# A change to a kernel

A Trainium2 kernel in Tile. Each change is traced through the code before it is run; then its result is given, and at the end why.

## The inputs

From the reference program:

~~~python
kernel_name = 'mk_seq_preln_d1_jaxref_r8_71c02e'
~~~

The reference program's inputs, by name, type and shape:

~~~text
L0_attn_x: float32 [2, 1024, 256]
L0_attn_q_kernel: float32 [256, 256]
L0_attn_k_kernel: float32 [256, 64]
L0_attn_v_kernel: float32 [256, 64]
L0_attn_out_kernel: float32 [256, 256]
L0_ffn_gate_w: float32 [60, 256]
L0_ffn_shared_gate_w: float32 [1, 256]
L0_ffn_w13: float32 [60, 352, 256]
L0_ffn_w2: float32 [60, 256, 176]
L0_ffn_se_gate_up_w: float32 [1408, 256]
L0_ffn_se_down_w: float32 [256, 704]
~~~

## The kernel

This version passes the check below. Parts that the changes do not touch are left out, as marked.

~~~python
from contextlib import ExitStack
import concourse.bass as bass
import concourse.tile as tile
from concourse import mybir
from concourse.masks import make_identity
from concourse._compat import with_exitstack
F32 = mybir.dt.float32
BF16 = mybir.dt.bfloat16
I32 = mybir.dt.int32
AF = mybir.ActivationFunctionType
ALU = mybir.AluOpType
AX = mybir.AxisListType
PSUM = bass.MemoryType.PSUM
P = 128
B, T, C = 2, 1024, 256
NT = B * T // P
TPB = T // P
NH, NKV, H = 16, 4, 16
G = NH // NKV
CC = C // P
QB = 512
NQ = T // QB
E, I = 60, 176
ISH = 704
NC2 = -(-ISH // P)
TOPK = 4
IB = I - P
W1C = 2 * P + 64 + IB
LN_EPS = 1e-5
RMS_EPS = 1e-6
FB = 512
RB = 4
CAPS = [208, 208, 208, 200, 192, 186, 182, 178, 176, 174, 172, 170, 168, 166, 164, 162, 160, 158]
CAPS += [156, 154, 154, 152, 150, 148, 146, 146, 144, 142, 142, 140, 140, 138, 138, 136, 136, 134]
CAPS += [128] * 24
CAP = max(CAPS)
SP = CAP // 2
ES = NT * P
OB = -(-(ES - min(CAPS)) // P)
SLT, TOK = C, C + TOPK
def first_of(cap):
    return -(-cap // 16) * 8
XA = 4
WA = 8
XR = C + 16
NEWTON = 3
PACE = mybir.DependencyInfo(mybir.DependencyClass.Sync, mybir.DependencyReason.SCHED_ONLY)
NONE = 1e6
# ... lines 49 to 65 left out
):
# ... lines 67 to 69 left out
    def pool(name, bufs, side="left", space=None):
        kw = {"side": side} if space is None else {"space": space}
        s = ExitStack()
        return s.enter_context(tc.tile_pool(name=name, bufs=bufs, reuse_waits="tile", **kw)), s
    const = ctx.enter_context(tc.tile_pool(name="const", bufs=1, side="left"))
    small = ctx.enter_context(tc.tile_pool(name="small", bufs=4, side="left"))
    wpool = ctx.enter_context(tc.tile_pool(name="wpool", bufs=WA, side="left"))
    acc = const.tile([P, NT, C], F32, name="acc")
    ident = const.tile([P, P], F32, name="ident")
    wgate_sb = const.tile([P, CC, E + 1], F32, name="wgate_sb")
    dram = ctx.enter_context(tc.tile_pool(name="dram", bufs=1, space=bass.MemoryType.DRAM))
    xg = dram.tile([E * ES + 2 * P, XR], F32, name="xg")
    yt = dram.tile([TOPK * NT * P, C], F32, name="yt")
    def row_stats(src, mv, i):
        st = small.tile([P, nc.vector.BN_STATS_DIM], F32, tag="st", name=f"st{i}")
        nc.vector.bn_stats(st, src)
        nc.vector.bn_aggr(mv, st)
    def rsqrt_of(dst, v):
        dims = list(v.shape)
        kind = "".join(str(n) for n in dims[1:])
        y = small.tile(dims, F32, tag=f"rs_y{kind}", name="rs_y")
        t = small.tile(dims, F32, tag=f"rs_t{kind}", name="rs_t")
# ... lines 92 to 100 left out
    share = const.tile([P, P], F32, name="share")
    nc.gpsimd.memset(share, 1.0 / C)
    tables = const.tile([P, 1], F32, name="tables")
    nc.scalar.activation(tables, share[:, 0:1], AF.Exp)
    make_identity(nc, ident)
    ends_of, ends_s = pool("ends", 1, "right")
    att, att_s = pool("att", 1, "right")
    pj, pj_s = pool("pj", 2, "right")
    xT_sb = pj.tile([P, CC, NT * P], F32, name="xT_sb", bufs=1)
    wqkv_sb = pj.tile([P, CC, NH * H + 2 * NKV * H], F32, name="wqkv_sb", bufs=1)
# ... lines 111 to 115 left out
    rope_sb = pj.tile([P, TPB, 2 * H], F32, name="rope_sb", bufs=1)
    nc.scalar.dma_start(rope_sb, rope)
    odd_sb = const.tile([P, 1], I32, name="odd_sb")
    nc.sync.dma_start(odd_sb, odd)
    wout_sb = ends_of.tile([P, G // 2, C], F32, name="wout_sb")
    nc.sync.dma_start(wout_sb, wout)
    nc.sync.dma_start(wgate_sb, wgate.rearrange("(c p) n -> p c n", p=P))
    tri_sb = const.tile([P, P + 2 * E], F32, name="tri_sb")
    nc.sync.dma_start(tri_sb, tri)
    room_sb = const.tile([E, 1], F32, name="room_sb")
# ... lines 126 to 131 left out
    kpad = [pj.tile([P, RB, H + NKV * 2 * H], F32, name=f"kpad{i}", bufs=1) for i in range(2)]
    vaug = att.tile([P, NT, NKV, 3 * H], F32, name="vaug")
# ... lines 134 to 136 left out
    void = pj.tile([SP, 2, XR], F32, name="void", bufs=1)
# ... lines 138 to 140 left out
        rows = xg[e * ES : e * ES + CAP, :].rearrange("(t p) c -> p t c", p=SP)
        nc.sync.dma_start(rows, void)
    zero = pj.tile([P, 2, C], F32, name="zero", bufs=1)
    nc.gpsimd.memset(zero, 0.0)
    for i in range(TOPK * NT // 2):
        rows = yt[2 * i * P : 2 * (i + 1) * P, :].rearrange("(t p) c -> p t c", p=P)
        nc.sync.dma_start(rows, zero)
    base = const.tile([P, E], F32, name="base")
    slotid = const.tile([P, E, 2], F32, name="slotid")
    keyrow = const.tile([P, E], F32, name="keyrow")
    keycol = const.tile([E, 1], F32, name="keycol")
    down = const.tile([E, E], F32, name="down")
    expno = const.tile([E, P], F32, name="expno")
    rankno = const.tile([E, 1], F32, name="rankno")
    slot1 = const.tile([P, 1], F32, name="slot1")
    rowno = const.tile([P, OB], F32, name="rowno")
    kplace = const.tile([P, TOPK], F32, name="kplace")
    tokno = const.tile([P, NT], F32, name="tokno")
# ... lines 159 to 177 left out
    tri_b = const.tile([P, P], BF16, name="tri_b")
    nc.gpsimd.tensor_copy(tri_b, tri_sb[:, 0:P])
    ones_b = const.tile([P, P], BF16, name="ones_b")
    nc.gpsimd.memset(ones_b, 1.0)
    ones_f = const.tile([E, P], F32, name="ones_f")
    nc.gpsimd.memset(ones_f, 1.0)
    pad = const.tile([P, RB, 8 - TOPK], F32, name="pad")
    for f in range(8 - TOPK):
        nc.gpsimd.memset(pad[:, :, f : f + 1], -1.0 - f)
    took = const.tile([P, NT, E], BF16, name="took")
    before = const.tile([P, NT + 1, E], BF16, name="before")
    nc.gpsimd.memset(before[:, 0, :], 0.0)
    mv2 = const.tile([P, NT, 2], F32, name="mv2")
    rstd2 = const.tile([P, NT], F32, name="rstd2")
    sg = const.tile([P, NT], F32, name="sg")
    wk = const.tile([P, NT, TOPK], F32, name="wk")
    cnt = const.tile([P, E], F32, name="cnt")
    nblk = const.tile([1, E + 1], I32, name="nblk")
    over = const.tile([P, E], F32, name="over")
    cap0 = const.tile([1, E], I32, name="cap0")
    start = const.tile([P, E], F32, name="start")
    byrank = const.tile([1, E], I32, name="byrank")
    mv = const.tile([P, NT, 2], F32, name="mv")
    ss = const.tile([P, 3, NT], F32, name="ss")
    rqk = const.tile([P, 3, NT], F32, name="rqk")
    qk0, qk0_s = pool("qk0", 1, "left")
    qT = [(qk0, att)[b].tile([P, G // 2, T], F32, name=f"qT{b}") for b in range(B)]
    kT = [(qk0, att)[b].tile([P, 2, T], F32, name=f"kT{b}") for b in range(B)]
# ... lines 206 to 208 left out
    def bank(n, name):
        return ps_misc.tile([P, n], F32, tag="misc", name=name)
    def any_bank(n, name):
        return ps_sc.tile([P, 2 * QB], F32, tag="sc", name=name)[:, 0:n]
    def warm(n):
        to = bank(P, "warm")
        for _ in range(n):
            nc.tensor.matmul(to, lhsT=ident, rhs=ident, start=True, stop=True)
    def center(a, b):
        mean = any_bank(b - a, f"wmean{a}")
        for c in range(CC):
            nc.tensor.matmul(
                mean, lhsT=share, rhs=wqkv_sb[:, c, a:b], start=c == 0, stop=c == CC - 1
            )
        nc.vector.tensor_tensor(
            wqkv_sb[:, :, a:b],
            wqkv_sb[:, :, a:b],
            mean[:, None, :].to_broadcast([P, CC, b - a]),
            ALU.subtract,
        )
    HH = H // 2
    TURNS = ((0, HH, H), (HH, 0, H + HH))
    def project_to(to, i, c0, n):
        for c in range(CC):
            nc.tensor.matmul(
                to,
                lhsT=xT_sb[:, c, i * P : (i + 1) * P],
                rhs=wqkv_sb[:, c, c0 : c0 + n],
                start=c == 0,
                stop=c == CC - 1,
            )
    def variance(tiles):
        for i in tiles:
            row_stats(acc[:, i, :], mv[:, i, :], i)
        of = slice(tiles[0], tiles[-1] + 1)
        nc.vector.tensor_scalar_add(ss[:, 2, of], mv[:, of, 1], LN_EPS)
    def norm(tiles, a, n):
        of = slice(tiles[0], tiles[-1] + 1)
        v = small.tile([P, 3, RB], F32, tag="ms", name=f"ms{tiles[0]}_{a}")[:, 0:n]
        for s in range(n):
            if a + s == 2:
                nc.vector.tensor_copy(v[:, s], ss[:, 2, of])
            else:
                nc.vector.scalar_tensor_tensor(
                    v[:, s],
                    ss[:, 2, of],
                    (RMS_EPS, H * RMS_EPS)[a + s],
                    ss[:, a + s, of],
                    ALU.mult,
                    ALU.add,
                )
        rsqrt_of(rqk[:, a : a + n, of], v)
    def rope_of(tiles):
        return rope_sb[:, tiles[0] % TPB : tiles[0] % TPB + len(tiles), :]
    def key_tiles(n):
        kv = pj.tile([P, RB, 2, NKV, H], F32, tag="kv", bufs=1, name=f"kv{n}")
        k1 = pj.tile([P, RB, NKV, H], F32, tag="k1", bufs=1, name=f"k1_{n}")
        k2 = pj.tile([P, RB, NKV, H], F32, tag="k2", bufs=1, name=f"k2_{n}")
        return kv, k1, k2
    def turn_keys(tiles, uk, k1, k2):
        pos = rope_of(tiles)
        nc.vector.tensor_tensor(
            k1, uk, pos[:, :, None, 0:H].to_broadcast([P, RB, NKV, H]), ALU.mult
        )
        for to, fr, s0 in TURNS:
            nc.vector.tensor_tensor(
                k2[:, :, :, to : to + HH],
                uk[:, :, :, fr : fr + HH],
                pos[:, :, None, s0 : s0 + HH].to_broadcast([P, RB, NKV, HH]),
                ALU.mult,
            )
        pad = kpad[tiles[0] // RB % 2][:, :, H:].rearrange("p t (g w) -> p t g w", g=NKV)
        nc.vector.tensor_add(pad[:, :, :, 0:H], k1, k2)
    def values(tiles, kv):
        for k, i in enumerate(tiles):
            nc.vector.tensor_scalar_mul(
                vaug[:, i].rearrange("p g (w h) -> p g w h", w=3)[:, :, 0:3:2, :],
                kv[:, k, 1][:, :, None, :].to_broadcast([P, NKV, 2, H]),
                rqk[:, 2, i : i + 1],
            )
    def keys(tiles, jj, bank, copy):
        tp = bank(RB * P, f"ktp{tiles[0]}_{jj}").rearrange("p (t n) -> p t n", t=RB)
        for k in range(RB):
            nc.tensor.transpose(
                tp[:, k, :], kpad[tiles[0] // RB % 2][:, k, H - H * jj :][:, 0:P], ident
            )
        c0 = tiles[0] % TPB * P
        copy(
            kT[tiles[0] // TPB][:, jj, c0 : c0 + RB * P], tp.rearrange("p t n -> p (t n)")
        )
    def queries(i, n, q, bank, copy):
        tp = bank(n * (G // 2) * P, f"qtp{i}").rearrange("p (j t n) -> p j t n", j=G // 2, t=n)
        for t in range(n):
            for jp in range(G // 2):
                nc.tensor.transpose(tp[:, jp, t, :], q[:, t, jp * P : (jp + 1) * P], ident)
        c0 = i % TPB * P
        copy(
            qT[i // TPB][:, :, c0 : c0 + n * P], tp.rearrange("p j t n -> p j (t n)")
        )
    def heads(u):
        return u.rearrange("p t (n h) -> p t n h", h=H)
    def project_first():
        tiles = range(RB)
        pos = rope_of(tiles)
        two = [P, 2, NH, H]
        pq = {}
        for k in range(0, RB, 2):
            pq[k] = any_bank(2 * NH * H, f"pq{k}").rearrange("p (t n) -> p t n", t=2)
            for t in range(2):
                project_to(pq[k][:, t], k + t, 0, NH * H)
        variance(tiles)
        t2 = pj.tile([P, RB, NH * H], F32, tag="t2", bufs=1, name="t2_0")
        for k in range(0, RB, 2):
            for t in range(2):
                sq = pj.tile([P, NH * H], F32, tag="sq", bufs=1, name=f"sq{k + t}")
                nc.scalar.activation(
                    sq,
                    pq[k][:, t],
                    AF.Square,
                    scale=(NH * H) ** -0.5,
                    accum_out=ss[:, 0, k + t : k + t + 1],
                )
            of_k = pos[:, k : k + 2]
            q1 = pj.tile([P, 2, NH * H], F32, tag="q1", name=f"q1_{k}")
            nc.vector.tensor_tensor(
                heads(q1), heads(pq[k]), of_k[:, :, None, 0:H].to_broadcast(two), ALU.mult
            )
            for to, fr, s0 in TURNS:
                nc.vector.tensor_tensor(
                    heads(t2[:, k : k + 2])[:, :, :, to : to + HH],
                    heads(pq[k])[:, :, :, fr : fr + HH],
                    of_k[:, :, None, s0 : s0 + HH].to_broadcast([P, 2, NH, HH]),
                    ALU.mult,
                )
            (nc.vector if k else nc.gpsimd).tensor_tensor(
                t2[:, k : k + 2], q1, t2[:, k : k + 2], ALU.add
            )
        pk = any_bank(RB * 2 * NKV * H, "pk0").rearrange("p (t n) -> p t n", t=RB)
        for k in tiles:
            project_to(pk[:, k], k, NH * H, 2 * NKV * H)
        kv, k1, k2 = key_tiles(0)
        nc.scalar.copy(kv.rearrange("p t w g h -> p t (w g h)"), pk)
        for k in tiles:
            sq = pj.tile([P, NKV * H], F32, tag="sqk1", bufs=1, name=f"sqk{k}")
            nc.scalar.activation(
                sq,
                kv[:, k, 0].rearrange("p g h -> p (g h)"),
                AF.Square,
                scale=NKV**-0.5,
                accum_out=ss[:, 1, k : k + 1],
            )
        warm(11)
        turn_keys(tiles, kv[:, :, 0], k1, k2)
        keys(tiles, 0, any_bank, nc.scalar.copy)
        keys(tiles, 1, any_bank, nc.scalar.copy)
        warm(7)
        norm(tiles, 0, 3)
        for k in tiles:
            r = rqk[:, 0, k : k + 1]
            if k < 2:
                nc.vector.tensor_scalar_mul(t2[:, k], t2[:, k], r)
            else:
                nc.scalar.activation(t2[:, k], t2[:, k], AF.Copy, scale=r)
        for k in tiles:
            queries(k, 1, t2[:, k : k + 1], any_bank, (nc.vector.tensor_copy, nc.scalar.copy)[k % 2])
        values(tiles, kv)
    def project(tiles):
        copy = nc.vector.tensor_copy
        set_ = tiles[0] // RB
        of = slice(tiles[0], tiles[-1] + 1)
        b = tiles[0] // TPB
        if b == 1:
            for k in range(0, RB, 2):
                variance(tiles[k : k + 2])
                yield
        pk = bank(RB * 2 * NKV * H, f"pk{set_}").rearrange("p (t n) -> p t n", t=RB)
        for k, i in enumerate(tiles):
            project_to(pk[:, k], i, NH * H, 2 * NKV * H)
        kv, k1, k2 = key_tiles(set_)
        copy(kv.rearrange("p t w g h -> p t (w g h)"), pk)
        uk = kv[:, :, 0]
        of_k = uk.rearrange("p t g h -> p t (g h)")
        def square_keys():
            sq = pj.tile([P, RB, NKV * H], F32, tag="sqk", bufs=1, name=f"sqk{set_}")
            nc.vector.scalar_tensor_tensor(sq, of_k, 1.0 / NKV, of_k, ALU.mult, ALU.mult)
            nc.vector.tensor_reduce(ss[:, 1, of], sq, AX.X, ALU.add)
        if b == 0:
            turn_keys(tiles, uk, k1, k2)
            square_keys()
            variance(tiles)
        else:
# ... lines 400 to 402 left out
            yield
            values(tiles, kv)
            nc.vector.tensor_tensor(
                of_k, of_k, rqk[:, 1, of, None].to_broadcast([P, RB, NKV * H]), ALU.mult
            )
            yield
            turn_keys(tiles, uk, k1, k2)
        yield
        for jj in range(2):
            keys(tiles, jj, bank, copy)
            if b == 0 and jj == 0:
                norm(tiles, 1, 2)
                values(tiles, kv)
            yield
        u = pj.tile([P, RB, NH * H], F32, tag="u", bufs=1, name=f"u{set_}")
        t2 = pj.tile([P, RB, NH * H], F32, tag="t2", bufs=1, name=f"t2_{set_}")
        pos = rope_of(tiles)
        for k in range(0, RB, 2):
            pq = bank(2 * NH * H, f"pq{tiles[k]}").rearrange("p (t n) -> p t n", t=2)
            for t in range(2):
                project_to(pq[:, t], tiles[k + t], 0, NH * H)
            copy(u[:, k : k + 2], pq)
            for t in (k, k + 1):
                sq = pj.tile([P, NH * H], F32, tag="sq", bufs=1, name=f"sq{tiles[t]}")
                nc.vector.scalar_tensor_tensor(
                    sq,
                    u[:, t],
                    1.0 / (NH * H),
                    u[:, t],
                    ALU.mult,
                    ALU.mult,
                    accum_out=ss[:, 0, tiles[t] : tiles[t] + 1],
                )
            for to, fr, s0 in TURNS:
                for t in (k, k + 1):
                    nc.gpsimd.tensor_tensor(
                        heads(t2[:, t : t + 1])[:, 0, :, to : to + HH],
                        heads(u[:, t : t + 1])[:, 0, :, fr : fr + HH],
                        pos[:, t, None, s0 : s0 + HH].to_broadcast([P, NH, HH]),
                        ALU.mult,
                    )
# ... lines 444 to 446 left out
        for k in range(0, RB, 2):
            for t in (k, k + 1):
                i = tiles[t]
                rq = rqk[:, 0, i : i + 1]
                q1 = pj.tile([P, 2, NH * H], F32, tag="q1", name=f"q1_{i}")[:, 0]
                q1 = q1.rearrange("p (n h) -> p n h", h=H)
                nc.vector.scalar_tensor_tensor(
                    q1,
                    heads(u[:, t : t + 1])[:, 0],
                    rq,
                    pos[:, t, None, 0:H].to_broadcast([P, NH, H]),
                    ALU.mult,
                    ALU.mult,
# ... lines 460 to 464 left out
            yield
            queries(tiles[k], 2, t2[:, k : k + 2], bank, copy)
            yield
    def scores(b, qb, jp, jj, s):
        t0, s0 = qb * QB, s * P
        scs = []
        for half in range(2):
            sc = ps_sc.tile([P, 2, QB], F32, tag="sc", name="sc")
            scs.append(sc)
            for gg in range(2):
                r = 32 * (2 * half + gg)
                nc.tensor.matmul(
                    sc[:, gg, :],
                    lhsT=kT[b][r : r + 32, jj, s0 : s0 + P],
                    rhs=qT[b][r : r + 32, jp, t0 : t0 + QB],
                    start=True,
                    stop=True,
                )
        es = []
        exps.clear()
        i = b * TPB + s
        for sc in scs:
            ex = att.tile([P, 2, QB], F32, tag="ex", bufs=4, name="ex")
            exps.append(
                nc.scalar.activation(ex, sc, AF.Exp, scale=rqk[:, 1, i : i + 1] if b == 0 else 1.0)
            )
            es.append(ex)
        return es
    SWAP = [(m + H) % 32 for m in range(32)]
    slow = []
    later = []
    exps = []
    weighs = []
    num = den = None
    def group_end(av, encT, jp, jj):
        nonlocal num, den
        if jj == 0:
            num = ends_of.tile([P, QB], F32, tag="num", bufs=2, name="num")
            den = ends_of.tile([P, QB], F32, tag="den", bufs=2, name="den")
            nc.vector.tensor_copy(num, av)
            slow.append(lambda d=den, n=num: nc.vector.stream_shuffle(d, n, SWAP))
            return
        while slow:
            slow.pop(0)()
        n, d = num, den
        den2 = ends_of.tile([P, QB], F32, tag="den2", bufs=1, name="den2")
        nc.vector.copy_predicated(n, odd_sb.to_broadcast([P, QB]), av)
        nc.vector.stream_shuffle(den2, av, SWAP)
        slow.append(lambda: nc.vector.copy_predicated(d, odd_sb.to_broadcast([P, QB]), den2))
        for c in range(0, QB, P):
            slow.append(lambda c=c: nc.vector.reciprocal(d[:, c : c + P], d[:, c : c + P]))
            if c // P % 2:
                h = slice(c - P, c + P)
                slow.append(lambda h=h: nc.vector.tensor_mul(encT[:, jp, h], n[:, h], d[:, h]))
    def out_step(i, t, encT):
        def step():
            po = bank(2 * C, f"po{i}").rearrange("p (t c) -> p t c", t=2)
            for k in range(2):
                for jp in range(G // 2):
                    nc.tensor.matmul(
                        po[:, k, :],
                        lhsT=encT[:, jp, (t + k) * P : (t + k + 1) * P],
                        rhs=wout_sb[:, jp, :],
                        start=jp == 0,
                        stop=jp == G // 2 - 1,
                    )
            nc.vector.tensor_add(acc[:, i : i + 2, :], po, acc[:, i : i + 2, :])
        return step
    scatters = []
    def route(n, tiles, gap, copy):
        nt = len(tiles)
        of_n = slice(tiles[0], tiles[-1] + 1)
        def rtile(tag, width, bufs=2):
            return rw.tile([P, RB, width], F32, tag=tag, bufs=bufs, name=f"{tag}{n}")[:, 0:nt, :]
        for k, i in enumerate(tiles):
            row_stats(acc[:, i, :], mv2[:, i, :], i)
            if k % 2:
                yield
        v = small.tile([P, nt], F32, tag="var2", name=f"var2_{n}")
# ... lines 544 to 546 left out
        for i in tiles:
# ... lines 548 to 554 left out
            )
        nc.gpsimd.tensor_copy(xs[:, of_n, TOK], tokno[:, of_n])
        yield
        if nt < RB:
            yield
        lg = rtile("lg", E + 1)
        for k in range(0, nt, 2):
            tp = bank(2 * CC * P, f"tp2_{tiles[k]}").rearrange("p (c t n) -> p c t n", c=CC, t=2)
            for t in range(2):
                for c in range(CC):
# ... lines 565 to 583 left out
        nmx = small.tile([P, RB], F32, tag="nmx", name=f"nmx{n}")[:, 0:nt]
# ... lines 585 to 594 left out
        sm = small.tile([P, RB], F32, tag="sm", name=f"sm{n}")[:, 0:nt]
# ... lines 596 to 640 left out
        def send(t, k, behind_of):
            i = tiles[t]
            at_ = const.tile([P, 1], I32, name=f"idx{i}_{k}")
            a = nc.vector.scalar_tensor_tensor(
                at_, a4[:, t, k : k + 1], -1.0, none[:, t, k : k + 1], ALU.add, ALU.add
            )
            if behind_of is not None:
                tc.add_manual_dep(a.ins, behind_of.ins.name, PACE, reason="scatters by turns")
            s = nc.gpsimd.indirect_dma_start(
                out=xg[:, :],
                out_offset=bass.IndirectOffsetOnAxis(ap=at_, axis=0),
                in_=xs[:, i, :],
                in_offset=None,
                bounds_check=E * ES - 1,
                oob_is_err=False,
            )
            if scatters:
                tc.declare_no_dep(s.ins, group="scatter", reason="rows of their own")
            tc.add_to_no_dep_group("scatter", s.ins)
            scatters.append(s)
# ... lines 661 to 663 left out
        def weigh(t, i):
            hit = rw.tile([P, E], F32, tag="hit", name=f"hit{n}")
            for k in range(TOPK):
                nc.vector.scalar_tensor_tensor(
                    hit,
                    slot[:, t, :],
                    at[:, t, k : k + 1],
                    cw[:, t, :],
                    ALU.is_equal,
                    ALU.mult,
                    accum_out=wk[:, i, k : k + 1],
                )
# ... lines 676 to 678 left out
    def count(bank):
# ... lines 680 to 695 left out
        ahead_of = rk.tile([E, E], F32, name="ahead_of")
        nc.vector.tensor_scalar(ahead_of, keyrow[0:E, :], keycol, 1.0, ALU.is_lt, ALU.mult)
        behind_it = rk.tile([E, 1], F32, name="behind_it")
        nc.vector.tensor_reduce(behind_it, ahead_of, AX.X, ALU.add)
        has = rk.tile([E, E], F32, name="has")
        nc.vector.tensor_scalar(has, down, behind_it, 1.0, ALU.is_equal, ALU.mult)
        key["ahead_of"], key["has"] = ahead_of, has
    def ranks(bank):
# ... lines 704 to 709 left out
        rank = rk.tile([P, E], F32, name="rank")
# ... lines 711 to 714 left out
        has_room = rk.tile([E, E], F32, name="has_room")
# ... lines 716 to 720 left out
        caps = rk.tile([P, E], F32, name="caps")
# ... lines 722 to 726 left out
        more = rk.tile([1, E, OB], F32, name="more_b")
# ... lines 728 to 733 left out
        blks = rk.tile([1, E + 1], F32, name="blks")
# ... lines 735 to 738 left out
    def shared(blocks, sw, ps_sg, ps_so):
        def ups(n, hs):
            for m in range(NC2):
                last = m == NC2 - 1
                ps = []
                for part in range(1 if last else 2):
                    p = ps_sg.tile([P, FB], F32, tag=f"sg{part}", name=f"sg{n}_{m}_{part}")
# ... lines 746 to 763 left out
        def downs(n, hs):
            for t in range(FB // P):
                i = n * (FB // P) + t
                po = ps_so.tile([P, C], F32, tag="so", name=f"so{i}")
# ... lines 768 to 781 left out
        ahead = None
        for n in blocks:
            hs = sw.tile([P, NC2, FB], F32, tag="hs", name=f"hs{n}")
# ... lines 785 to 790 left out
    def up(xT, w, h, n, ps_gu, name):
        ab = ps_gu.tile([P, 2, P * 2], F32, tag="gua", name=f"gua{name}")
        ps = {"ga": ab[:, 0, :], "ua": ab[:, 1, :]}
        ps["gub"] = ps_gu.tile([P, P * 2], F32, tag="gub", name=f"gub{name}")
        for part, c0, m in (("ga", 0, P), ("ua", P, P), ("gub", 2 * P, 64 + IB)):
            for c in range(CC):
                nc.tensor.matmul(
                    ps[part][0:m, 0:n],
                    lhsT=w[:, c * W1C + c0 : c * W1C + c0 + m],
                    rhs=xT[:, c, 0:n],
                    start=c == 0,
                    stop=c == CC - 1,
                )
        nc.scalar.activation(h[:, 0, 0:n], ps["ga"][:, 0:n], AF.Silu)
        nc.vector.tensor_mul(h[:, 0, 0:n], h[:, 0, 0:n], ps["ua"][:, 0:n])
        nc.scalar.activation(h[0:IB, 1, 0:n], ps["gub"][64 : 64 + IB, 0:n], AF.Silu)
        nc.vector.tensor_mul(h[0:IB, 1, 0:n], h[0:IB, 1, 0:n], ps["gub"][0:IB, 0:n])
    scattered = []
    def send_back(y, at):
        s = nc.gpsimd.indirect_dma_start(
            out=yt[:, :],
            out_offset=bass.IndirectOffsetOnAxis(ap=at, axis=0),
            in_=y,
            in_offset=None,
            bounds_check=TOPK * NT * P - 1,
            oob_is_err=False,
        )
        if scattered:
            tc.declare_no_dep(s.ins, group="back", reason="rows of their own")
        tc.add_to_no_dep_group("back", s.ins)
        scattered.append(s)
    def place(dst, rows, me, behind=0.0):
        n = rows.shape[0]
        k0 = small.tile([n, 1], F32, tag="k0", name="k0")
        hit = small.tile([n, TOPK], F32, tag="wh", name="wh")
        nc.vector.scalar_tensor_tensor(
            hit, rows[:, SLT : SLT + TOPK], me, kplace[0:n, :], ALU.is_equal, ALU.mult,
            accum_out=k0,
        )
        nc.vector.scalar_tensor_tensor(
            dst, k0, behind, rows[:, TOK : TOK + 1], ALU.add, ALU.add
        )
    n2 = sum(cap > P for cap in CAPS)
    by_4 = [r for k in range(4) for r in range(k, n2, 4)]
    turn_of = [
        r for _, r in sorted(
            [((k + 0.5) / n2, r) for k, r in enumerate(by_4)]
            + [((k + 0.5) / (E - n2), n2 + k) for k in range(E - n2)]
        )
# ... lines 840 to 842 left out
    def expert_at(r):
        if r not in nos:
            nos[r] = nc.values_load(
                byrank[0:1, r : r + 1],
                engines=(mybir.EngineType.SP,),
                min_val=0,
                max_val=E - 1,
            )
        return nos[r]
    def bring(k):
        no = expert_at(turn_of[k])
        w = wpool.tile([P, CC * W1C + 2 * C], F32, tag="w", name=f"w{k}")
        nc.sync.dma_start(w, wexp[bass.ds(no, 1)].rearrange("o p c -> p (o c)"))
        ws.append(w)
    order = [
        (b, qb, jp, jj, s)
# ... lines 859 to 861 left out
        for jj in range(2)
        for s in range(TPB)
    ]
    with tc.manual_schedule(engines={mybir.EngineType.PE}), ExitStack() as both:
        both.enter_context(
            tc.manual_schedule(
                engines={mybir.EngineType.Activation, mybir.EngineType.DVE, mybir.EngineType.Pool}
            )
        )
        warm(5)
        center(0, NH * H)
        center(NH * H, 3 * P)
        project_first()
        late = project(range(RB, TPB))
        R = len(order)
        RQ = R // (B * NQ)
        behind = [(0, late)]
        for k in (2, 3):
            behind.append((0, project(range(k * RB, (k + 1) * RB))))
        ends = []
        def fill(r):
            if ends and ends[0][0] <= r:
                ends.pop(0)[1]()
                return
            while behind and behind[0][0] <= r:
                try:
                    next(behind[0][1])
                    return
                except StopIteration:
                    behind.pop(0)
        encT = av = None
        ahead = scores(*order[0])
        for r, (b, qb, jp, jj, s) in enumerate(order):
            if r == R // B:
# ... lines 896 to 899 left out
                qk0_s.close()
                fc, fc_s = pool("fc", 1, "left")
                xs = fc.tile([P, NT, XR], F32, name="xs")
                nc.gpsimd.memset(xs[:, :, C:XR], 0.0)
                x2T = fc.tile([P, CC, NT * P], F32, name="x2T")
                ws1_sb = fc.tile([P, CC, 2 * ISH], F32, name="ws1_sb")
                nc.sync.dma_start(ws1_sb, ws1.rearrange("(c p) n -> p c n", p=P))
                ws2_sb = fc.tile([P, NC2, C], F32, name="ws2_sb")
                nc.sync.dma_start(ws2_sb, ws2.rearrange("(c p) n -> p c n", p=P))
                rw, rw_s = pool("rw", 2, "left")
                for n in range(B * NQ - 1):
                    tiles = range(n * RB, (n + 1) * RB)
                    behind.append(
                        ((n + 1) * RQ + 8, route(n, tiles, 3, nc.vector.tensor_copy))
                    )
            es = ahead
            if r + 1 < R:
                ahead = scores(*order[r + 1])
            if r != 1 and s < TPB - 1:
                fill(r)
            if jp == 0 and jj == 0 and s == 0:
                encT = ends_of.tile(
                    [P, G // 2, QB], F32, tag="encT", bufs=1, name=f"encT{b}_{qb}"
                )
            if s == 0:
                av = ps_av.tile([P, QB], F32, tag="av", name=f"av{b}_{qb}_{jp}_{jj}")
# ... lines 926 to 953 left out
        def bank(n, name):
            turns[0] += 1
            of = (ps_misc, ps_m2)[turns[0] % 2]
            return of.tile([P, n], F32, tag="misc", name=name)
# ... lines 958 to 961 left out
        rest = [
            route(NT // RB - 1 + k, range(NT - RB + k * h, NT - RB + (k + 1) * h), 1, nc.scalar.copy)
            for k in range(2)
        ]
# ... lines 966 to 969 left out
        def order_experts():
            count(bank)
            yield
            steps = ranks(bank)
            next(steps)
            for k in range(WA):
                bring(k)
            yield
            yield from steps
# ... lines 979 to 983 left out
        half = len(blocks) // 2
        for r, _ in enumerate(shared(blocks[:half], sw, ps_sg, ps_so)):
            if ends:
                fill(R + r)
            for k, steps in enumerate(rest):
                if r >= 3 + 3 * k and next(steps, R) == R:
                    went[k] = True
            if all(went):
                next(ranked, None)
            for _ in range(1 if r < 2 * (2 * NC2 - 1) else 2):
                if later or weighs and r >= 12:
                    (later or weighs).pop(0)()
        assert not ends and all(went) and next(ranked, R) == R
        for piece in later + weighs:
            piece()
        sp_s.close()
        both.close()
        rk_s.close()
        for s in (ps_so_s, ps_sg_s, ps_m2_s, ps_misc_s, sw_s, rw_s, ends_s):
            s.close()
        eh, eh_s = pool("eh", 1, "right")
        hbuf = [eh.tile([P, 2, CAP], F32, name=f"hbuf{i}") for i in range(3)]
        for h in hbuf:
            nc.gpsimd.memset(h, 0.0)
        ew, ew_s = pool("ework", 4, "right")
        ps_x, ps_x_s = pool("ps_x", 2, space=PSUM)
        ps_gu, ps_gu_s = pool("ps_gu", 2, space=PSUM)
        ps_y, ps_y_s = pool("ps_y", 2, space=PSUM)
        def tile_of(cap):
            return (first_of(cap), 2) if cap > P else (cap, 1)
        def rows_of(r):
            rows, n = tile_of(CAPS[r])
            no = expert_at(r)
            xe = ew.tile([P, 2, XR], F32, tag="xe", bufs=XA + 3, name=f"xe{r}")[0:rows, 0:n, :]
            nc.sync.dma_start(
                xe, xg[bass.ds(no * ES, n * rows), :].rearrange("(t p) c -> p t c", p=rows)
            )
            return xe
        def turned(r, xe):
            rows, n = tile_of(CAPS[r])
            tp = ps_x.tile([P, CC, CAP], F32, tag="tpe", name=f"tpe{r}")[:, :, 0 : CAPS[r]]
            for t in range(n):
                m = min(rows, CAPS[r] - t * rows)
                for c in range(CC):
                    nc.tensor.transpose(
                        tp[:, c, t * rows : t * rows + m],
                        xe[0:m, t, c * P : (c + 1) * P],
                        ident[0:m, 0:m],
                    )
            xT = ew.tile([P, CC, CAP], F32, tag="xT", name=f"xT{r}")[:, :, 0 : CAPS[r]]
            nc.vector.tensor_copy(xT, tp)
            return xT
        def second(r, w, h, xe):
            rows, n = tile_of(CAPS[r])
            dst = ew.tile([P, 2], I32, tag="dst", name=f"dst{r}")[0:rows, :]
            for t in range(n):
                behind = tri_sb[0:rows, P + E + r : P + E + r + 1] if t else 0.0
                place(dst[:, t : t + 1], xe[:, t, :], slotid[0:rows, r, t : t + 1], behind)
            po = ps_y.tile([P, 2, C], F32, tag="ye", name=f"ye{r}")[0:rows, 0:n, :]
            ys = ew.tile([P, 2, C], F32, tag="ys", name=f"ys{r}")[0:rows, 0:n, :]
            for t in range(n):
                for k in range(2):
                    nc.tensor.matmul(
                        po[:, t, :],
                        lhsT=h[:, k, t * rows : (t + 1) * rows],
                        rhs=w[:, CC * W1C + k * C : CC * W1C + (k + 1) * C],
                        start=k == 0,
                        stop=k == 1,
                    )
            nc.scalar.copy(ys, po)
            for t in range(n):
                send_back(ys[:, t, :], dst[:, t : t + 1])
        with tc.manual_schedule(
            engines={mybir.EngineType.Activation, mybir.EngineType.DVE, mybir.EngineType.SP}
        ):
            xes = {}
            xTs = {}
            for k in range(XA):
                xes[k] = rows_of(turn_of[k])
            with tc.issue_after(added[-1].ins):
                xTs[0] = turned(turn_of[0], xes[0])
            xTs[1] = turned(turn_of[1], xes[1])
            ahead = None
            for k, r in enumerate(turn_of):
                h = hbuf[k % 3]
                up(xTs.pop(k), ws[k], h, CAPS[r], ps_gu, f"{r}")
                last = (r, ws[k], h, xes.pop(k))
                if k + 2 < E:
                    xTs[k + 2] = turned(turn_of[k + 2], xes[k + 2])
                if ahead is not None:
                    second(*ahead)
                ahead = last
                if k + XA < E:
                    xes[k + XA] = rows_of(turn_of[k + XA])
                if 1 <= k and WA + k - 1 < E:
                    bring(WA + k - 1)
            second(*ahead)
    def over_block(e, j, c0, w):
        r0 = nc.snap(e * ES + c0 + j * P)
        xo = ew.tile([P, XR], F32, tag="xo", bufs=1, name="xo")
        nc.sync.dma_start(xo, xg[bass.ds(r0, P), :])
        ok = small.tile([P, 1], I32, tag="ok", name="ok")
        nc.vector.tensor_tensor(ok, rowno[:, bass.ds(j, 1)], over[:, bass.ds(e, 1)], ALU.is_lt)
        xz = ew.tile([P, XR], F32, tag="xz", bufs=1, name="xz")
        nc.gpsimd.memset(xz, 0.0)
        nc.gpsimd.memset(xz[:, TOK : TOK + 1], NONE)
        nc.vector.copy_predicated(xz, ok.to_broadcast([P, XR]), xo)
        me = small.tile([P, 1], F32, tag="me", name="me")
        nc.vector.tensor_add(me, rowno[:, bass.ds(j, 1)], start[:, bass.ds(e, 1)])
        dst = ew.tile([P, 1], I32, tag="dst", name="dst_o")
        place(dst, xz, me)
        tp = ps_x.tile([P, CC, P], F32, tag="tpe", name="tpe_o")
        for c in range(CC):
            nc.tensor.transpose(tp[:, c, :], xz[:, c * P : (c + 1) * P], ident)
        xT = ew.tile([P, CC, P], F32, tag="xT", name="xT_o")
        nc.scalar.copy(xT, tp)
        h = hbuf[0]
        up(xT, w, h, P, ps_gu, "_o")
        po = ps_y.tile([P, C], F32, tag="ye", name="ye_o")
        for k in range(2):
            nc.tensor.matmul(
                po,
                lhsT=h[:, k, 0:P],
                rhs=w[:, CC * W1C + k * C : CC * W1C + (k + 1) * C],
                start=k == 0,
                stop=k == 1,
            )
        ys = ew.tile([P, C], F32, tag="ys", name="ys_o")
        nc.vector.tensor_copy(ys, po)
        send_back(ys, dst)
    most = nc.values_load(nblk[0:1, E : E + 1], min_val=0, max_val=OB)
    with tc.If(most > 0):
        with tc.For_i(0, E) as e:
            n_e = nc.values_load(nblk[0:1, bass.ds(e, 1)], min_val=0, max_val=OB)
            with tc.If(n_e > 0):
                w = wpool.tile([P, CC * W1C + 2 * C], F32, tag="w", name="w_o")
                nc.sync.dma_start(w, wexp[bass.ds(e, 1)].rearrange("o p c -> p (o c)"))
                c0 = nc.values_load(
                    cap0[0:1, bass.ds(e, 1)], min_val=min(CAPS), max_val=CAP
                )
                with tc.For_i(0, n_e) as j:
# ... lines 1125 to 1131 left out
    def gather(i):
        got = gw.tile([P, TOPK, C], F32, tag="got", name=f"got{i}")
        rows = yt.rearrange("(k n p) c -> n p k c", k=TOPK, p=P)
        nc.sync.dma_start(got, rows[i])
        for k in range(TOPK):
            nc.vector.scalar_tensor_tensor(
                acc[:, i, :], got[:, k, :], wk[:, i, k : k + 1], acc[:, i, :], ALU.mult, ALU.add
            )
# ... lines 1140 to 1153 left out
def _laid_out(inputs):
# ... lines 1155 to 1183 left out
    half = np.tile([first_of(cap) if cap > P else 0 for cap in CAPS], (P, 1)).astype(np.float32)
# ... lines 1185 to 1199 left out
def kernel(**inputs):
# ... lines 1201 to 1205 left out
    for name, a in _laid_out(inputs).items():
        a = np.ascontiguousarray(a)
        arrays[f"in_{name}_dram"] = a
        args.append(
            nc.dram_tensor(
# ... lines 1211 to 1213 left out
    args.append(nc.dram_tensor("out_0_dram", (B, T, C), F32, kind="ExternalOutput").ap())
# ... lines 1215 to 1219 left out
~~~

## The check

Each version is built for the chip and then run in the instruction-level simulator with its race detector on. The run must end, and the outputs must be finite and agree with the reference within bounds. A version can fail by a data race, a semaphore race, a deadlock, NaN or inf, wrong values, a read of memory that it has not written, or a refusal by the build. The simulator fills memory that was never written with NaN and refuses most reads of bytes that still belong to an earlier tile. Tile gives a tile its slot at its first write; tiles of one tag take their slots in the order in which the code first writes them, while other ready work may be reordered; a deadlock over slots is found when the kernel is built.

## Change 1, to the kernel above

~~~diff
--- before.py
+++ after.py
@@ -34,6 +34,7 @@
 CAPS += [156, 154, 154, 152, 150, 148, 146, 146, 144, 142, 142, 140, 140, 138, 138, 136, 136, 134]
 CAPS += [128] * 24
 CAP = max(CAPS)
+BY_COLUMNS = 176
 SP = CAP // 2
 ES = NT * P
 OB = -(-(ES - min(CAPS)) // P)
@@ -261,10 +262,9 @@
     def rope_of(tiles):
         return rope_sb[:, tiles[0] % TPB : tiles[0] % TPB + len(tiles), :]
     def key_tiles(n):
-        kv = pj.tile([P, RB, 2, NKV, H], F32, tag="kv", bufs=1, name=f"kv{n}")
         k1 = pj.tile([P, RB, NKV, H], F32, tag="k1", bufs=1, name=f"k1_{n}")
         k2 = pj.tile([P, RB, NKV, H], F32, tag="k2", bufs=1, name=f"k2_{n}")
-        return kv, k1, k2
+        return k1, k2
     def turn_keys(tiles, uk, k1, k2):
         pos = rope_of(tiles)
         nc.vector.tensor_tensor(
@@ -346,7 +346,8 @@
         pk = any_bank(RB * 2 * NKV * H, "pk0").rearrange("p (t n) -> p t n", t=RB)
         for k in tiles:
             project_to(pk[:, k], k, NH * H, 2 * NKV * H)
-        kv, k1, k2 = key_tiles(0)
+        kv = pj.tile([P, RB, 2, NKV, H], F32, tag="kv", name="kv0")
+        k1, k2 = key_tiles(0)
         nc.scalar.copy(kv.rearrange("p t w g h -> p t (w g h)"), pk)
         for k in tiles:
             sq = pj.tile([P, NKV * H], F32, tag="sqk1", bufs=1, name=f"sqk{k}")
@@ -357,11 +358,23 @@
                 scale=NKV**-0.5,
                 accum_out=ss[:, 1, k : k + 1],
             )
-        warm(11)
-        turn_keys(tiles, kv[:, :, 0], k1, k2)
-        keys(tiles, 0, any_bank, nc.scalar.copy)
-        keys(tiles, 1, any_bank, nc.scalar.copy)
-        warm(7)
+        ahead = range(RB, TPB)
+        pk = bank(RB * 2 * NKV * H, "pk1").rearrange("p (t n) -> p t n", t=RB)
+        for k, i in enumerate(ahead):
+            project_to(pk[:, k], i, NH * H, 2 * NKV * H)
+        kv_a = pj.tile([P, RB, 2, NKV, H], F32, tag="kv", name="kv1")
+        nc.scalar.copy(kv_a.rearrange("p t w g h -> p t (w g h)"), pk)
+        u_a = pj.tile([P, RB, NH * H], F32, tag="u", bufs=1, name="u1")
+        pq_a = {}
+        for k, to in ((0, any_bank), (2, bank)):
+            pq_a[k] = to(2 * NH * H, f"pq{RB + k}").rearrange("p (t n) -> p t n", t=2)
+            for t in range(2):
+                project_to(pq_a[k][:, t], ahead[k + t], 0, NH * H)
+            if k == 0:
+                nc.scalar.copy(u_a[:, 0:2], pq_a[0])
+                turn_keys(tiles, kv[:, :, 0], k1, k2)
+                keys(tiles, 0, any_bank, nc.scalar.copy)
+                keys(tiles, 1, any_bank, nc.scalar.copy)
         norm(tiles, 0, 3)
         for k in tiles:
             r = rqk[:, 0, k : k + 1]
@@ -371,8 +384,10 @@
                 nc.scalar.activation(t2[:, k], t2[:, k], AF.Copy, scale=r)
         for k in tiles:
             queries(k, 1, t2[:, k : k + 1], any_bank, (nc.vector.tensor_copy, nc.scalar.copy)[k % 2])
+        nc.scalar.copy(u_a[:, 2:4], pq_a[2])
         values(tiles, kv)
-    def project(tiles):
+        return kv_a, u_a
+    def project(tiles, kv=None, u=None):
         copy = nc.vector.tensor_copy
         set_ = tiles[0] // RB
         of = slice(tiles[0], tiles[-1] + 1)
@@ -381,11 +396,13 @@
             for k in range(0, RB, 2):
                 variance(tiles[k : k + 2])
                 yield
-        pk = bank(RB * 2 * NKV * H, f"pk{set_}").rearrange("p (t n) -> p t n", t=RB)
-        for k, i in enumerate(tiles):
-            project_to(pk[:, k], i, NH * H, 2 * NKV * H)
-        kv, k1, k2 = key_tiles(set_)
-        copy(kv.rearrange("p t w g h -> p t (w g h)"), pk)
+        if kv is None:
+            pk = bank(RB * 2 * NKV * H, f"pk{set_}").rearrange("p (t n) -> p t n", t=RB)
+            for k, i in enumerate(tiles):
+                project_to(pk[:, k], i, NH * H, 2 * NKV * H)
+            kv = pj.tile([P, RB, 2, NKV, H], F32, tag="kv", name=f"kv{set_}")
+            copy(kv.rearrange("p t w g h -> p t (w g h)"), pk)
+        k1, k2 = key_tiles(set_)
         uk = kv[:, :, 0]
         of_k = uk.rearrange("p t g h -> p t (g h)")
         def square_keys():
@@ -414,14 +431,17 @@
                 norm(tiles, 1, 2)
                 values(tiles, kv)
             yield
-        u = pj.tile([P, RB, NH * H], F32, tag="u", bufs=1, name=f"u{set_}")
+        made = u is not None
+        if not made:
+            u = pj.tile([P, RB, NH * H], F32, tag="u", bufs=1, name=f"u{set_}")
         t2 = pj.tile([P, RB, NH * H], F32, tag="t2", bufs=1, name=f"t2_{set_}")
         pos = rope_of(tiles)
         for k in range(0, RB, 2):
-            pq = bank(2 * NH * H, f"pq{tiles[k]}").rearrange("p (t n) -> p t n", t=2)
-            for t in range(2):
-                project_to(pq[:, t], tiles[k + t], 0, NH * H)
-            copy(u[:, k : k + 2], pq)
+            if not made:
+                pq = bank(2 * NH * H, f"pq{tiles[k]}").rearrange("p (t n) -> p t n", t=2)
+                for t in range(2):
+                    project_to(pq[:, t], tiles[k + t], 0, NH * H)
+                copy(u[:, k : k + 2], pq)
             for t in (k, k + 1):
                 sq = pj.tile([P, NH * H], F32, tag="sq", bufs=1, name=f"sq{tiles[t]}")
                 nc.vector.scalar_tensor_tensor(
@@ -507,9 +527,13 @@
         while slow:
             slow.pop(0)()
         n, d = num, den
+        both = ends_of.tile([P, QB], F32, tag="both", bufs=1, name="both")
         den2 = ends_of.tile([P, QB], F32, tag="den2", bufs=1, name="den2")
-        nc.vector.copy_predicated(n, odd_sb.to_broadcast([P, QB]), av)
-        nc.vector.stream_shuffle(den2, av, SWAP)
+        nc.vector.tensor_copy(both, av)
+        def take():
+            nc.vector.copy_predicated(n, odd_sb.to_broadcast([P, QB]), both)
+            nc.vector.stream_shuffle(den2, both, SWAP)
+        slow.append(take)
         slow.append(lambda: nc.vector.copy_predicated(d, odd_sb.to_broadcast([P, QB]), den2))
         for c in range(0, QB, P):
             slow.append(lambda c=c: nc.vector.reciprocal(d[:, c : c + P], d[:, c : c + P]))
@@ -871,8 +895,7 @@
         warm(5)
         center(0, NH * H)
         center(NH * H, 3 * P)
-        project_first()
-        late = project(range(RB, TPB))
+        late = project(range(RB, TPB), *project_first())
         R = len(order)
         RQ = R // (B * NQ)
         behind = [(0, late)]
@@ -1005,6 +1028,9 @@
         hbuf = [eh.tile([P, 2, CAP], F32, name=f"hbuf{i}") for i in range(3)]
         for h in hbuf:
             nc.gpsimd.memset(h, 0.0)
+        ybuf = [eh.tile([P, CC, CAP], F32, name=f"ybuf{i}") for i in range(2)]
+        for yT in ybuf:
+            nc.gpsimd.memset(yT, 0.0)
         ew, ew_s = pool("ework", 4, "right")
         ps_x, ps_x_s = pool("ps_x", 2, space=PSUM)
         ps_gu, ps_gu_s = pool("ps_gu", 2, space=PSUM)
@@ -1039,20 +1065,48 @@
             for t in range(n):
                 behind = tri_sb[0:rows, P + E + r : P + E + r + 1] if t else 0.0
                 place(dst[:, t : t + 1], xe[:, t, :], slotid[0:rows, r, t : t + 1], behind)
-            po = ps_y.tile([P, 2, C], F32, tag="ye", name=f"ye{r}")[0:rows, 0:n, :]
-            ys = ew.tile([P, 2, C], F32, tag="ys", name=f"ys{r}")[0:rows, 0:n, :]
-            for t in range(n):
+            po = ps_y.tile([P, 2, C], F32, tag="ye", name=f"ye{r}")
+            down = w[:, CC * W1C :].rearrange("p (k c) -> p k c", k=2)
+            def send(po):
+                ys = ew.tile([P, 2, C], F32, tag="ys", name=f"ys{r}")[0:rows, 0:n, :]
+                nc.scalar.copy(ys, po[0:rows, 0:n, :])
+                for t in range(n):
+                    send_back(ys[:, t, :], dst[:, t : t + 1])
+            if not P < CAPS[r] <= BY_COLUMNS:
+                for t in range(n):
+                    for k in range(2):
+                        nc.tensor.matmul(
+                            po[0:rows, t, :],
+                            lhsT=h[:, k, t * rows : (t + 1) * rows],
+                            rhs=down[:, k, :],
+                            start=k == 0,
+                            stop=k == 1,
+                        )
+                send(po)
+                return None
+            for c in range(CC):
                 for k in range(2):
                     nc.tensor.matmul(
-                        po[:, t, :],
-                        lhsT=h[:, k, t * rows : (t + 1) * rows],
-                        rhs=w[:, CC * W1C + k * C : CC * W1C + (k + 1) * C],
+                        po[:, c, 0 : CAPS[r]],
+                        lhsT=down[:, k, c * P : (c + 1) * P],
+                        rhs=h[:, k, 0 : CAPS[r]],
                         start=k == 0,
                         stop=k == 1,
                     )
-            nc.scalar.copy(ys, po)
-            for t in range(n):
-                send_back(ys[:, t, :], dst[:, t : t + 1])
+            yT = ybuf[0]
+            ybuf.reverse()
+            nc.scalar.copy(yT[:, :, 0 : CAPS[r]], po[:, :, 0 : CAPS[r]])
+            def turn():
+                tp = ps_y.tile([P, 2, C], F32, tag="ye", name=f"yr{r}")
+                for t in range(n):
+                    for c in range(CC):
+                        nc.tensor.transpose(
+                            tp[0:rows, t, c * P : (c + 1) * P],
+                            yT[:, c, t * rows : (t + 1) * rows],
+                            ident,
+                        )
+                send(tp)
+            return turn
         with tc.manual_schedule(
             engines={mybir.EngineType.Activation, mybir.EngineType.DVE, mybir.EngineType.SP}
         ):
@@ -1063,21 +1117,26 @@
             with tc.issue_after(added[-1].ins):
                 xTs[0] = turned(turn_of[0], xes[0])
             xTs[1] = turned(turn_of[1], xes[1])
-            ahead = None
+            ahead = left = None
             for k, r in enumerate(turn_of):
                 h = hbuf[k % 3]
                 up(xTs.pop(k), ws[k], h, CAPS[r], ps_gu, f"{r}")
                 last = (r, ws[k], h, xes.pop(k))
                 if k + 2 < E:
                     xTs[k + 2] = turned(turn_of[k + 2], xes[k + 2])
+                turn, left = left, None
                 if ahead is not None:
-                    second(*ahead)
+                    left = second(*ahead)
+                if turn is not None:
+                    turn()
                 ahead = last
                 if k + XA < E:
                     xes[k + XA] = rows_of(turn_of[k + XA])
                 if 1 <= k and WA + k - 1 < E:
                     bring(WA + k - 1)
-            second(*ahead)
+            for turn in (left, second(*ahead)):
+                if turn is not None:
+                    turn()
     def over_block(e, j, c0, w):
         r0 = nc.snap(e * ES + c0 + j * P)
         xo = ew.tile([P, XR], F32, tag="xo", bufs=1, name="xo")
~~~

### Trace

1. The hunks, in order.
   - `BY_COLUMNS = 176` is a new constant.
   - `key_tiles` loses `kv`. Tag `kv` goes from `bufs=1` to the default of `pj`, which is 2.
   - `project_first` drops `warm(11)` and `warm(7)`. It makes `pk1` and `pq6` in `bank` (tag `misc`), `pq4` in `any_bank` (tag `sc`), plus `kv1` and `u1`, and returns the last two.
   - `project` takes `kv` and `u` and skips making them when given.
   - `group_end` copies `av` to a new tile `both` (2 KiB) and defers two readers through `take`.
   - The call site becomes `project(range(RB, TPB), *project_first())`.
   - Two `ybuf` tiles `[P, 2, 208]` are added and memset on Pool.
   - `second` gets a column path for 128 < cap <= 176 and returns a deferred `turn`. The expert loop carries it in `left`.

2. `project_first` runs at the call, since the starred arguments are evaluated before the generator object exists. Tiles 4..7 are projected from `xT_sb[:, c, i * P : (i + 1) * P]` with the centred `wqkv_sb`; both `center` calls precede it. `pk1` is 4*128 = 512 floats, one bank. `pq4` and `pq6` are 2*256 floats each. The copies match shapes: `kv_a` as `[P, 4, 128]`, `u_a[:, 0:2]` and `u_a[:, 2:4]` as `[P, 2, 256]`. ScalarE may read PSUM. Every byte of `u_a` is written before `project` reads it.

3. Can the fixed PE and ACT orders lock over PSUM slots? Tag `sc` is first written in the order pq0, pq2, pk0, pq4, ktp0, ktp1, qtp0..3.
   - ACT order is the squares, the `kv0` copy, the `kv0` squares, the `kv_a` copy, `u_a[:, 0:2]`, two key copies, scales, odd query copies, `u_a[:, 2:4]`.
   - With only two `sc` slots, pq4 needs the release of pq2, whose readers are squares and DVE products traced earlier. ktp0 needs pk0, copied earlier. ktp1 needs pq4, copied before the key copies.
   - With only one `misc` slot, pk1 follows the write-only `warm` tile. pq6 follows pk1, whose reader is an earlier ACT copy. pq6 stays until the end of `project_first`, but the queries use `any_bank`.
   - Each wait points backward, even at these slot counts, though the pool lines are left out.

4. Tags in `pj`. `kv0` and `kv1` hold the two slots; `kv2` waits for `kv0`, last read by `values(tiles, kv)` at the end of `project_first`. `u` has one slot: `u1` comes first, and set 2's `u` is made after the late generator's readers. `t2_1` follows `t2_0`'s query transposes. `k1`/`k2` are written for set 0, then set 1, and `turn_keys` for set 0 is traced first. Had `kv` kept one slot, `kv1`'s ACT write would have preceded the key turning of `kv0` in program order; the removed `bufs=1` avoids that.

5. Are the late keys still traced before use? The yields are unchanged. `fill` runs at r = 0, then 2. Trip 0 does `turn_keys`, `square_keys` and `variance`; trip 2 does `keys` jj = 0, `norm` and `values`. At r = 3 `scores(*order[4])` reads `kT` columns 512:640 for jj = 0 and `rqk[:, 1, 4]`; both were written at r = 2. The second jj half comes at r = 3, well before r = 11 issues the scores of order[12].

6. The removed warm matmuls wrote a tile nobody read, so no data dependency leaves with them. The clock may be colder, which concerns time only.

7. `group_end`: local `both` hides the outer `ExitStack` of that name only inside this function, so `both.close()` keeps its meaning.
   - At jj = 1 the loop `while slow: slow.pop(0)()` empties the list, so the previous `take` has read the single `both` slot before the new copy.
   - It also runs `stream_shuffle(d, n, SWAP)` before `take` changes `n`.
   - `take` writes `den2` before the next entry reads it. `num` and `den` have two slots, and group g's entries are flushed by group g+1's jj = 1, before group g+2 writes them.
   - Nothing of `av` stays deferred, since the copy is immediate.

8. Does the extra `slow` entry, 8 instead of 7, delay `encT` past `out_step`? The lines that pop `slow` and fill `ends` are among those left out (926 to 953), so this cannot be settled and is not counted as a fault. The printed flush bounds the entries only at the next jj = 1.

9. Column path, first trip with cap 176: `rows` = 88, n = 2. `down[:, k, c*P:(c+1)*P]` is `[128, 128]` and `h[:, k, 0:176]` is `[128, 176]`, so `po[:, c, 0:176]` receives y transposed. `po` is 2*256*4 = 2048 bytes, one bank. The c = 0 group ends before c = 1 sets its first-matmul flag; the Trainium skill's PSUM page says that flag clears bits and not data, so c = 0's sums stay. Local `down` hides the constant `down` only in `second`; `count` keeps the other.

10. `turn` reads `yT[:, c, t*rows:(t+1)*rows]`, `[128, 88]`, with the full `ident`, giving `[88, 128]` in `tp`. The four pieces fill exactly the `[88, 2, 256]` that `send` copies. `yT` has 128 partitions, so the full identity fits.
    - Middle case, cap 170: `first_of` gives 88, so columns 170..175 are read but not rewritten. `nc.gpsimd.memset(yT, 0.0)` covers them, and a later expert leaves finite values.
    - The removed row path likewise took `h` columns past the cap, stale or zero, and these rows' destinations come from the same `place`.
    - Cap 134 gives 72 and 144 columns, inside 208. Caps 178 to 208 and 128 keep the row arithmetic, with the `[0:rows, 0:n, :]` slice moved into operands.

11. Expert loop: trip k issues `up(k)`, `second(k-1)`, then `turn` for k-2.
    - At k = 0 both are None. At k = 1 `second` runs for position 0. At k = 2 `second(1)` writes the other `ybuf`, then position 0 turns. `second(2)` at k = 3 reuses the first buffer only after that turn, and Tile tracks the read.
    - At the end the tuple evaluates `second(*ahead)` first, then `left`, then the new `turn`: none is lost.

12. Could tag `ye` (2 slots) deadlock with the later `turn`? With two column experts the order is po1, po2, tp1, po3, tp2. ACT copies in that same order. tp1 waits on the copy of po1 and reads `yT` from that copy; po3 waits on the copy of po2; tp2 waits on the copy of tp1, all earlier on ACT. `dst` has four slots and lives one trip longer, needing two or three. `ys` is first written in send order. `w`, `h` and `xe` are not read by `turn`, so `bring` and `hbuf` timing holds.

13. `send_back` order changes by a trip only; destinations are rows of their own, and the later gather depends on `yt` through Tile. GpSimd touches no PSUM: `ybuf` is SBUF.

14. Space: growth is 2048 bytes in `pj`, 2048 in `ends`, and 3328 in `eh`. The total cannot be formed with `rw`, `rk` and `sw` partly left out.

15. Weighing: no step reaches a fault. The riskiest new access is the deferred `yT` read of columns past the cap, closed by the memset and by the two alternating buffers. Remaining doubt lies in the unprinted `slow` pacing and the space total. The forecast is that the version runs and agrees with the reference.

Verdict before the run: it passes the check (chance of passing: 76 in 100).

### Result

The version passed the check.

## Why change 1 passed

A near version read memory that it had not written, or went out of bounds:

~~~text
RuntimeError: Attempt to read data for psum tensor yr12_4419 (id: 399) accessed memory that's potentially conflicting with
  - yr8_4360 (line 1096, id: 394)
~~~

From that version to this one:

~~~diff
--- before.py
+++ after.py
@@ -1029,4 +1029,7 @@
         for h in hbuf:
             nc.gpsimd.memset(h, 0.0)
+        ybuf = [eh.tile([P, CC, CAP], F32, name=f"ybuf{i}") for i in range(2)]
+        for yT in ybuf:
+            nc.gpsimd.memset(yT, 0.0)
         ew, ew_s = pool("ework", 4, "right")
         ps_x, ps_x_s = pool("ps_x", 2, space=PSUM)
@@ -1091,14 +1094,14 @@
                         stop=k == 1,
                     )
-            yT = ew.tile([P, CC, CAP], F32, tag="yT", bufs=2, name=f"yT{r}")[:, :, 0 : CAPS[r]]
-            nc.scalar.copy(yT, po[:, :, 0 : CAPS[r]])
+            yT = ybuf[0]
+            ybuf.reverse()
+            nc.scalar.copy(yT[:, :, 0 : CAPS[r]], po[:, :, 0 : CAPS[r]])
             def turn():
                 tp = ps_y.tile([P, 2, C], F32, tag="ye", name=f"yr{r}")
                 for t in range(n):
-                    m = min(rows, CAPS[r] - t * rows)
                     for c in range(CC):
                         nc.tensor.transpose(
-                            tp[0:m, t, c * P : (c + 1) * P],
-                            yT[:, c, t * rows : t * rows + m],
+                            tp[0:rows, t, c * P : (c + 1) * P],
+                            yT[:, c, t * rows : (t + 1) * rows],
                             ident,
                         )
~~~

Copying whole row blocks out of PSUM was the weak place. `send(tp)` reads `po[0:rows, 0:n, :]`, so the turn must write all `rows` partitions of both blocks.

For r = 12 the cap is 168, and `first_of(168)` is 88. Two blocks cover 176 rows, 8 more than the cap.

The near version wrote `tp[0:m, ...]` with `m = min(rows, CAPS[r] - t * rows)`, which is 80 in the second block. Partitions 80 to 87 there still belonged to `yr8`, whose cap of 176 had filled all 88. The tag `ye` is first written as ye8, ye12, yr8, ye38, yr12, so with two slots (`pool("ps_y", 2, space=PSUM)`) `yr12` takes the slot of `yr8`. The message names that pair.

Now `tp[0:rows, t, c * P : (c + 1) * P]` is written from `yT[:, c, t * rows : (t + 1) * rows]`. Columns 168 to 175 of `yT` exist because `ybuf` is 208 wide, and `nc.gpsimd.memset(yT, 0.0)` wrote them once. Neither buffer is a new tile per expert.

The deciding rule, a read of bytes still belonging to an earlier tile, is the checker's, as the message shows. Where the rows past a cap finally land depends on left-out lines; the run agreed with the reference.

On a chip. No chip run of this version is shown, and a pass in the simulator leaves that open.

The trace in hindsight. Step 10 decided it: the transposes fill exactly what `send` copies, and the memset covers columns past the cap; its cap 170 case (columns 170..175) recounts correctly. It checks the fill by shape, without stating that a partial fill would expose an earlier tile's bytes.

Step 3 is false in "Tag `sc` is first written in the order pq0, pq2": `center` uses `any_bank` before that, so `wmean0` and `wmean256` come first. Its slot pairs still hold, since both come before pq0 and leave the order from pq0 on as it was.

Step 11 is false in "At k = 2 `second(1)` writes the other `ybuf`, then position 0 turns": `turn_of` begins 0, 36, 4, 37, 8, 12, and caps 208, 128, 192 and 128 take the row path. The first `ybuf` write is for r = 8 at k = 5 and the first turn is at k = 6. Its order argument still holds for the column experts, since a turn comes one trip after its `second` and a buffer is reused two column experts later.

Steps 8 and 14 rested on left-out lines; the pass settles both for the simulator. Step 3's slot counts were assumed, because the pool lines are left out.

To carry over. When a PSUM tile from a rotating tag is written in partial row blocks, compare the rows written with the rows the evacuating copy reads, at a cap that does not fill the last block. Then check that the source columns past the cap were ever written.
